# A change to a kernel

A Trainium2 kernel in raw Bass. Each change is traced through the code before it is run; then its result is given, and at the end why.

## The inputs

From the reference program:

~~~python
kernel_name = 'mk_macaron_d1_jaxref_r4_4d12ae'
~~~

The reference program's inputs, by name, type and shape:

~~~text
L0_attn_x: float32 [8, 1024, 256]
L0_attn_maa_x: float32 [256]
L0_attn_maa_w: float32 [256]
L0_attn_maa_k: float32 [256]
L0_attn_maa_v: float32 [256]
L0_attn_maa_r: float32 [256]
L0_attn_maa_g: float32 [256]
L0_attn_maa_w1: float32 [256, 160]
L0_attn_maa_w2: float32 [5, 32, 256]
L0_attn_Wr: float32 [256, 256]
L0_attn_Wk: float32 [256, 256]
L0_attn_Wv: float32 [256, 256]
L0_attn_Wo: float32 [256, 256]
L0_attn_gate_w1: float32 [256, 64]
L0_attn_gate_w2: float32 [64, 256]
L0_attn_time_decay: float32 [256]
L0_attn_decay_w1: float32 [256, 64]
L0_attn_decay_w2: float32 [64, 256]
L0_attn_u: float32 [4, 64]
L0_attn_ln_g: float32 [256]
L0_attn_ln_b: float32 [256]
L0_ffn_router_w: float32 [16, 256]
L0_ffn_router_b: float32 [16]
L0_ffn_w1: float32 [16, 256, 1024]
L0_ffn_b1: float32 [16, 1024]
L0_ffn_w2: float32 [16, 1024, 256]
L0_ffn_b2: float32 [16, 256]
~~~

## The kernel

This version passes the check below. Parts that the changes do not touch are left out, as marked.

~~~python
import concourse.bass as bass
from concourse import mybir
from contextlib import ExitStack
F32 = mybir.dt.float32
F32R = mybir.dt.float32r
U32 = mybir.dt.uint32
ALU = mybir.AluOpType
ACT = mybir.ActivationFunctionType
AX = mybir.AxisListType
P = 128
T = 8192
SEQ = 1024
D = 256
DC = D // P
E = 16
TOPK = 2
# ... lines 17 to 19 left out
NT = T // P
GQ = 4
NG = NT // GQ
GT = GQ * P
BS = 256
NB = CAP // BS
H = 4
N = 64
LEVELS = 7
# ... lines 29 to 48 left out
    def __init__(self, eng, sem, base=0):
        self.eng, self.sem, self.base, self.n = eng, sem, base, 0
# ... lines 51 to 94 left out
def route(nc, S, tag):
    with ExitStack() as ctx:
        def sb(name, shape, dt=F32):
            return ctx.enter_context(nc.sbuf_tensor(f"{tag}r_{name}", shape, dt))
        def ps(name, shape):
            return ctx.enter_context(nc.psum_tensor(f"{tag}r_{name}", shape, F32))
        def sem(name):
            return S.sem(f"{tag}_{name}")
        RING = 4
# ... lines 104 to 134 left out
        scattered = [sem(f"scattered{u}") for u in range(RING)]
# ... lines 136 to 152 left out
        with nc.Block() as block:
# ... lines 154 to 186 left out
            def _(dve):
# ... lines 188 to 208 left out
                def choose(g):
# ... lines 210 to 301 left out
            def _(pe):
                def prefix(g):
                    u = g % 2
                    pe.wait_ge(counts_ready, g + 1)
                    pe.wait_ge(seen_ready, g + 1)
                    pe.matmul(pC[u][:, :, :], S.before[:, :], cnt[u][:, :, :], start=True, stop=False)
                    for j in range(GQ - 1):
                        pe.matmul(pC[u][:, j + 1:, :], S.ones[:, :],
                                  cnt[u][:, j:j + 1, :].to_broadcast([P, GQ - 1 - j, E]), start=False, stop=False)
                    pe.matmul(pC[u][:, :, :], S.ones[:, :], seen[u][:, :].unsqueeze(1).to_broadcast([P, GQ, E]),
                              start=False, stop=True).then_inc(prefix_ready, 1)
# ... lines 313 to 338 left out
            def _(act):
                def normalise(g):
                    u = g % 2
                    act.wait_ge(shift_ready, g + 1)
                    if g >= RING:
                        act.wait_ge(scattered[g % RING], g // RING * (16 * GQ * TOPK))
                    for q in range(GQ):
                        t = act.activation(row[g % RING][:, q, 0:D], xin[g % XRING][:, q, :], ACT.Identity,
                                           bias=shift[u][:, q:q + 1], scale=rstd[u][:, q:q + 1])
                    t.then_inc(xn_ready, 1)
# ... lines 349 to 383 left out
def experts(nc, S, tag):
    with ExitStack() as ctx:
        def sb(name, shape, dt=F32):
            return ctx.enter_context(nc.sbuf_tensor(f"{tag}e_{name}", shape, dt))
        def ps(name, shape):
            return ctx.enter_context(nc.psum_tensor(f"{tag}e_{name}", shape, F32))
        def sem(name):
            return S.sem(f"{tag}_{name}")
# ... lines 392 to 395 left out
        UNITS = CAP // BS
# ... lines 397 to 409 left out
        to = [sb(f"to{m}", [P, 2], U32) for m in range(UNITS)]
# ... lines 411 to 420 left out
        turned = sem("turned")
# ... lines 422 to 453 left out
        with nc.Block() as block:
            @block.sync
            def _(sp):
                def weights(i, u, k):
# ... lines 458 to 460 left out
                    src = w1_d[e][:, k, :] if k < 2 else w2_d[e][:, (k - 2) * 4:(k - 1) * 4, :]
# ... lines 462 to 500 left out
            def _(pe):
# ... lines 502 to 534 left out
                def down(i, c):
# ... lines 536 to 542 left out
                    for q in range(SIZES[b] // P):
                        if f == 0 and q % 2 == 0 and due(ii * NU + emptied(u, b, q // 2) + 1):
                            pe.wait_ge(out_ready, ii * NU + emptied(u, b, q // 2) + 1)
                        ts = slice(q * P, (q + 1) * P)
# ... lines 547 to 634 left out
            def _(dve):
# ... lines 636 to 639 left out
                def split_x(i, u, m):
# ... lines 641 to 643 left out
                    ts = slice(m % 2 * BS, m % 2 * BS + BS)
# ... lines 645 to 665 left out
                def out(i, u, m):
# ... lines 667 to 677 left out
                    dve.tensor_tensor(ob[m][:, :, :], pO[:, banks, D:2 * D],
                                      b2[u][:, :].unsqueeze(1).to_broadcast([P, 2, D]), ALU.add).then_inc(out_part, 1)
                    dve.wait_ge(out_part, n + 1)
                    dve.tensor_tensor(ob[m][:, :, :], pO[:, banks, 0:D], ob[m][:, :, :],
                                      ALU.add).then_inc(out_ready, 1)
# ... lines 683 to 717 left out
def mix_and_route(nc, S):
    with ExitStack() as ctx:
        def sb(name, shape, dt=F32):
# ... lines 721 to 727 stand in the diff
        mv = sb("mv", [P, GQ, 2])
        rstd = [sb(f"rstd{u}", [P, GQ]) for u in range(2)]
        shift = [sb(f"shift{u}", [P, GQ]) for u in range(2)]
        xT = [sb(f"xT{u}", [P, DC, GT + 1]) for u in range(2)]
# ... lines 732 to 743 stand in the diff
        RP = [sb(f"RP{u}", [P, DC, GT]) for u in range(2)]
        KS = [sb(f"KS{u}", [P, DC, GT]) for u in range(2)]
        RU = sb("RU", [P, DC, GT])
        V = [sb(f"V{u}", [P, GQ, D]) for u in range(2)]
        G = [sb(f"G{u}", [P, GQ, D]) for u in range(2)]
        A = sb("A", [P, 2 * 2 * GQ, N])
        Af = sb("Af", [P, 2 * 2 * GQ, P])
        KR = sb("KR", [P, GQ, D])
        xn = KR
# ... lines 753 to 759 stand in the diff
        minus_half = sb("minus_half", [P, GQ * H])
        rvar = sb("rvar", [P, GQ * H])
        row = [sb(f"row{u}", [P, GQ, ROW]) for u in range(RING)]
        sidx = [sb(f"sidx{u}", [P, GQ, TOPK], U32) for u in range(RING)]
# ... lines 764 to 786 left out
        ch = sb("ch", [P, 8, DC])
        maa_w1 = sb("maa_w1", [P, DC, P + N])
        maa_w2 = sb("maa_w2", [P, D])
        maa_w2r = sb("maa_w2r", [N, D])
        Wr, Wk, Wv, Wo = (sb(n, [P, DC, D]) for n in ("Wr", "Wk", "Wv", "Wo"))
# ... lines 792 to 794 left out
        dgw2 = sb("dgw2", [P, D])
        ln_g = sb("ln_g", [P, D])
        ln_b = sb("ln_b", [P, D])
        PP = ctx.enter_context(nc.psum_tensor("m_PP", [P, 2, GT], F32))
# ... lines 799 to 803 left out
        STRIPS = [0, 4, 1, 2]
        REST = 3
# ... lines 806 to 815 left out
        x_loaded = [sem(f"x_loaded{u}") for u in range(XIN)]
        x_stored = [sem(f"x_stored{u}") for u in range(XOUT)]
# ... lines 818 to 824 left out
        rate_ready, w_ready, tot_done, rp_done, ks_done = (
            sem(n) for n in ("rate_ready", "w_ready", "tot_done", "rp_done", "ks_done"))
        prod_ready, prod_used, af_ready, av_done = (sem(n) for n in ("prod_ready", "prod_used", "af_ready", "av_done"))
        state_done, y_ready, gates_ready, yg_ready, yr_ready = (
            sem(n) for n in ("state_done", "y_ready", "gates_ready", "yg_ready", "yr_ready"))
        pt_full, pt_free = sem("pt_full"), sem("pt_free")
        full = [sem(f"full{k}") for k in range(NBK)]
        free = [sem(f"free{k}") for k in range(NBK)]
        rshift_ready, rown_ready, row_ready, dif_ready, ex_ready, counts_ready, seen_ready = (
            sem(n) for n in ("rshift_ready", "rown_ready", "row_ready", "dif_ready", "ex_ready", "counts_ready",
# ... lines 835 to 837 left out
        scattered = [sem(f"scattered{u}") for u in range(RING)]
        in_grp, out_grp = (S.acc[a][0:T, :].rearrange("(g q p) d -> g p q d", p=P, q=GQ) for a in "ab")
        STEPS = range(-2, NG + 3)
        live = lambda g: 0 <= g < NG
        tiles = lambda g: slice(g * GQ, (g + 1) * GQ)
        KRT, IN, ROUTE, YG = "KRT", "IN", "ROUTE", "YG"
        turns, fills, roots, turn_of = {}, {}, {}, [0] * NBK
        for s in STEPS:
            for name, g in ((KRT, s - 1), (ROUTE, s - 2), (IN, s + 2), (YG, s - 1)):
                if live(g):
                    turns[name, g] = len(turns)
# ... lines 849 to 862 stand in the diff
                    turn_of[k] += 1
        def hold(eng, s, n):
            if n > 0:
                eng.wait_ge(s, n)
        def bank(name, g):
            return B[fills[name, g][0]]
        def filled(eng, name, g):
            if live(g):
                k, n = fills[name, g]
                eng.wait_ge(full[k], n + 1)
        def drained(eng, name, g):
            if live(g):
                k, n = fills[name, g]
                eng.wait_ge(free[k], n + 1)
        def drains(ins, name, g):
            ins.then_inc(free[fills[name, g][0]], 1)
        def turned(eng, name, g):
            if live(g):
                eng.wait_ge(pt_full, turns[name, g] + 1)
# ... lines 882 to 884 left out
        def states(g):
            return g // 2 * 14 + g % 2 * 8
# ... lines 887 to 893 stand in the diff
        flat = lambda t: t[:, :, :].rearrange("p c t -> p (c t)")
        def split(a, l):
# ... lines 896 to 898 left out
        with nc.Block() as block:
            @block.sync
            def _(sp):
                def load(g):
                    if live(g):
                        drained(sp, "O1", g - XIN)
                        sp.dma_start(xin[g % XIN][:, :, :], in_grp[g]).then_inc(x_loaded[g % XIN], 16)
                for g in range(3):
                    load(g)
                for dst, src in loads:
                    sp.dma_start(dst, src).then_inc(weights_loaded, 16)
# ... lines 910 to 912 left out
                for g in range(NG):
                    drained(sp, "O0", g)
                    drained(sp, "O1", g)
                    sp.dma_start(out_grp[g], xout[g % XOUT][:, :, :]).then_inc(x_stored[g % XOUT], 16)
                    load(g + XIN)
                for u in range(XOUT):
                    sp.wait_ge(x_stored[u], len(range(u, NG, XOUT)) * 16)
            @block.vector
            def _(dve):
# ... lines 922 to 932 left out
                def norm_in(g):
                    dve.wait_ge(x_loaded[g % XIN], g // XIN * 16 + 16)
# ... lines 935 to 953 left out
                def centre_wv():
                    dve.wait_ge(weights_loaded, 16 * len(loads))
                    by_head = Wv[:, :, :].rearrange("p c (h n) -> p (c h) n", n=N)
                    c(dve.tensor_reduce(wv_mean[:, :], by_head, AX.X, ALU.add))
                    c.settle()
                    c(dve.tensor_scalar(wv_mean[:, :], wv_mean[:, :], 1.0 / N, None, ALU.mult))
                    c.settle()
                    dve.tensor_tensor(by_head, by_head, wv_mean[:, :].unsqueeze(2).to_broadcast([P, DC * H, N]),
# ... lines 962 to 968 stand in the diff
                    filled(dve, "LG", g - 1)
                    for k in range(DC):
                        dve.scalar_tensor_tensor(out=xxx[:, k, :], in0=xx[:, k, :], scalar=ch[:, 0, k:k + 1],
                                                 in1=x[:, k, 1:GT + 1], op0=ALU.mult,
                                                 op1=ALU.add).then_inc(xxx_ready, 1)
                def mix_in(g, m):
                    f, k = mix_of(m)
                    filled(dve, f"M{m}", g)
                    hold(dve, mixed, g * 10 + m - TMP + 1)
# ... lines 978 to 989 stand in the diff
                        hold(dve, af_ready, g * 3)
                        hold(dve, prod_used, g * 7)
# ... lines 992 to 997 left out
                    to, frm = A[:, :, :], PP[:, :, :].rearrange("p h (a n) -> p (h a) n", n=N)
# ... lines 999 to 1007 left out
                def decay_right(g, l):
                    dve.wait_ge(prod_ready, g * 8 + l + 2)
                    if l == 0:
                        dve.wait_ge(w_ready, g + 1)
# ... lines 1012 to 1027 left out
                def state(g):
# ... lines 1029 to 1032 left out
                    for q in range(chunks(g)):
                        hold(dve, state_done, states(g) + 2 * q)
                        at = g % 2 * GQ + q
                        for r in range(2):
                            dve.scalar_tensor_tensor(
                                out=St[:, at + 1, r, :], in0=St[:, at, r, :],
                                scalar=whole[g % 2][:, r * GQ + q:r * GQ + q + 1], in1=u[:, q, r, :],
                                op0=ALU.mult, op1=ALU.add).then_inc(state_done, 1)
                    dve.wait_ge(state_done, states(g) + 2 * chunks(g))
                    dve.sem_inc(free[fills["U", g][0]], 1)
                def spread(g):
                    drained(dve, "Y0", g)
                    drained(dve, "Y1", g)
# ... lines 1046 to 1048 left out
                    dve.tensor_scalar(mvar[:, :], var[:, :], 1.0 / N, 0.00064, ALU.mult, ALU.add).then_inc(var_ready, 1)
# ... lines 1050 to 1071 left out
                def choose(g):
                    u = g % 2
                    filled(dve, "L", g)
                    drains(dve.tensor_tensor(logit[:, :, :], bank("L", g)[:, 0:GQ * E].rearrange("p (q e) -> p q e", e=E),
                                             S.rb[:, :].unsqueeze(1).to_broadcast([P, GQ, E]), ALU.add), "L", g)
# ... lines 1077 to 1097 left out
                    dve.tensor_tensor(cnt[u][:, :, :], ohk[:, :, 0, :], ohk[:, :, 1, :],
                                      ALU.add).then_inc(counts_ready, 1)
                    if g + 1 < NG:
# ... lines 1101 to 1105 left out
                        dve.tensor_tensor(seen[1 - u][:, :], seen[u][:, :], sumc[:, :],
                                          ALU.add).then_inc(seen_ready, 1)
                def places(g):
# ... lines 1109 to 1112 left out
                    drains(dve.tensor_tensor(pex[:, :, :].rearrange("p (q k) e -> p q k e", k=TOPK), ohk,
                                             pC.unsqueeze(2).to_broadcast([P, GQ, TOPK, E]), ALU.mult), "C", g)
                def assign(g):
                    u, w = g % 2, g % RING
                    drained(dve, "C", g)
# ... lines 1118 to 1126 left out
                    if g >= RING:
                        dve.wait_ge(scattered[w], g // RING * (16 * GQ * TOPK))
# ... lines 1129 to 1151 left out
                def factors(g, l):
                    if live(g):
                        decay_right(g, l)
                        decay_left(g, l)
                def keep(g, n):
                    if live(g):
                        take(g, n)
# ... lines 1159 to 1169 stand in the diff
                        norm_in(X)
# ... lines 1171 to 1207 stand in the diff
                def totals(g):
                    pool.wait_ge(w_ready, g + 1)
                    for l in range(LEVELS):
# ... lines 1211 to 1217 left out
                        to = part_of[l + 1] if l + 1 < LEVELS else whole[g % 2]
                        pool.tensor_tensor(to[:, :], pieces(l)[:, :, 0], pieces(l)[:, :, 1],
                                           ALU.mult).then_inc(tot_done, 1)
                def mix_add(g, m):
                    f, k = mix_of(m)
                    drained(pool, f"M{m}", g)
                    filled(pool, last_use[f], g - 1)
                    pool.tensor_tensor(xf[f][:, k, :], tmp[m % TMP][:, :], xT[g % 2][:, k, 1:GT + 1],
                                       ALU.add).then_inc(mixed, 1)
                def root(g, m_, r_, h_, ready, done, part):
                    pool.wait_ge(ready, g + 1)
                    pool.tensor_scalar(r_[:, :], m_[:, :, 1], 1e-5, None, ALU.add).then_inc(root_part, 1)
# ... lines 1230 to 1234 left out
                def root_in(g):
                    hold(pool, xn_ready, g - 1)
                    root(g, mv, rstd[g % 2], shift[g % 2], mv_ready, shift_ready, roots[IN, g])
                def root_route(g):
                    hold(pool, rown_ready, g)
                    root(g, rmv, rrstd, rshift, rmv_ready, rshift_ready, roots[ROUTE, g])
                def root_spread(g):
# ... lines 1242 to 1254 stand in the diff
                def gate(g):
                    pool.wait_ge(y_ready, g * 2 + 2)
                    pool.wait_ge(gates_ready, g * 2 + 2)
                    pool.tensor_tensor(Y[:, :, :], Y[:, :, :], G[g % 2][:, :, :], ALU.mult).then_inc(yg_ready, 1)
                def scatter(g, qs):
# ... lines 1260 to 1263 left out
                    for q in qs:
                        if g * GQ + q < SLABS:
                            pool.wait_ge(S.emptied["b"][g * GQ + q], 16)
                        for k in range(TOPK):
                            pool.indirect_dma_start(
                                S.slots["b"][:, :], bass.IndirectOffsetOnAxis(ap=sidx[w][:, q, k:k + 1], axis=0),
                                row[w][:, q, :], None, bounds_check=E * CAP - 1,
                                oob_is_err=False).then_inc(scattered[w], 16)
# ... lines 1272 to 1279 left out
                for s in STEPS:
                    if s == -1:
                        pool.wait_ge(weights_loaded, 16 * len(loads))
# ... lines 1283 to 1309 stand in the diff
                    turned(act, name, g)
                    act.copy(to, PT[:, :, :]).then_inc(pt_free, 1)
# ... lines 1312 to 1317 stand in the diff
                    turned(act, IN, g - 1)
                    filled(act, "U", g - 3)
                    for q in range(GQ):
                        t = act.activation(xn[:, q, :], xin[g % XIN][:, q, :], ACT.Identity,
                                           bias=shift[g % 2][:, q:q + 1], scale=rstd[g % 2][:, q:q + 1])
                    t.then_inc(xn_ready, 1)
                def arrived(g):
                    hold(act, mixed, (g - 1) * 10)
                    hold(act, xxx_ready, (g - 1) * 2)
                    if g == 0:
                        act.wait_ge(cleared, 1)
                    if g % 2:
                        untied(act, IN, g - 1)
                        act.copy(xT[1][:, :, 0:1], xT[0][:, :, GT:GT + 1])
                    untie(IN, g, xT[g % 2][:, :, 1:GT + 1])
                def normalise_route(g):
                    w = g % RING
                    act.wait_ge(rshift_ready, g + 1)
                    if g >= RING:
                        act.wait_ge(scattered[w], g // RING * (16 * GQ * TOPK))
# ... lines 1338 to 1341 left out
                def outputs(g):
                    hold(act, yr_ready, g)
                    turned(act, YG, g - 1)
                    for h in range(2):
                        filled(act, f"Y{h}", g)
                        src = bank(f"Y{h}", g)[:, :].rearrange("p (a n) -> p a n", n=N)
                        at = lambda t: heads(t).rearrange("p (a h) n -> p a h n", h=2)[:, :, h, :]
                        act.copy(at(Y), src).then_inc(y_ready, 1)
                        drains(act.activation(at(Y2), src, ACT.Square), f"Y{h}", g)
                def low(g):
# ... lines 1352 to 1364 stand in the diff
                        filled(act, f"K{k}", g)
                        drains(act.copy(KS[g % 2][:, k, :], bank(f"K{k}", g)[:, :]), f"K{k}", g)
                def queries(g):
                    filled(act, "Y1", g - 2)
                    hold(act, prod_ready, (g - 1) * 8 + 1)
                    for k in range(DC):
                        filled(act, f"R{k}", g)
# ... lines 1372 to 1390 stand in the diff
                    act.activation(wl[:, :], wl[:, :], ACT.Exp).then_inc(rate_ready, 1)
                    act.wait_ge(rate_ready, g + 1)
# ... lines 1393 to 1404 stand in the diff
                def shares(g):
                    act.wait_ge(dif_ready, g + 1)
                    act.activation(ex[g % 2][:, :], dif[g % 2][:, :], ACT.Exp).then_inc(ex_ready, 1)
                for s in STEPS:
                    L, F, X, K, R = s, s + 1, s + 2, s - 1, s - 2
                    if s == -1:
                        act.wait_ge(weights_loaded, 16 * len(loads))
                    if live(K):
                        key_rows(K)
                    if live(F):
# ... lines 1415 to 1449 stand in the diff
                    k, n = fills[name, g]
                    hold(pe, free[k], n)
                    return B[k]
                def fills_up(ins, name, g):
                    ins.then_inc(full[fills[name, g][0]], 1)
                def level(g, n):
                    ks, rp = KS[g % 2], RP[g % 2] if n else RU
                    if n == 0:
                        for name in ("K0", "K1", "R0", "R1"):
                            drained(pe, name, g)
# ... lines 1460 to 1466 left out
                    for r in range(2):
                        for q in range(GQ):
                            to = slice((r * GQ + q) * N, (r * GQ + q + 1) * N)
                            for c in range(2 if n < 7 else 1):
                                ts = slice(q * P + c * N, q * P + c * N + N)
                                ss = ts if n < 7 else slice(q * P + N, q * P + P)
                                for h in range(2):
                                    rows = slice(h * N, h * N + N)
# ... lines 1475 to 1488 left out
                def turn_in(g):
                    pe.wait_ge(xn_ready, g + 1)
                    turn(IN, g, lambda q, k: xn[:, q, k * P:(k + 1) * P], by_channel)
# ... lines 1492 to 1494 left out
                def turn_out(g):
                    pe.wait_ge(yr_ready, g + 1)
                    turn(YG, g, lambda q, k: Y2[:, q, k * P:(k + 1) * P], by_channel)
                def updates(g):
                    untied(pe, KRT, g)
                    drained(pe, "V0", g)
                    drained(pe, "V1", g)
# ... lines 1502 to 1509 left out
                def inside(g):
                    pe.wait_ge(af_ready, g * 3 + 3)
                    for h in range(2):
                        b = fill(f"Y{h}", g)
                        for q in range(GQ):
                            for r in range(2):
                                cs = slice(r * P + h * N, r * P + h * N + N)
                                t = pe.matmul(b[:, q * P + r * N:q * P + r * N + N], Af[:, h * 8 + r * GQ + q, :],
                                              V[g % 2][:, q, cs], start=(q == 0 and r == 0), stop=False,
                                              skip_group_check=True)
                    t.then_inc(av_done, 1)
# ... lines 1521 to 1551 stand in the diff
                    b = {name: fill(name, g) for name in ("DW", "GW")}
                    for k in range(DC):
                        for name, w, f, o in (("DW", dw1, 0, 0), ("GW", gw1, 4, N)):
                            t = pe.matmul(b[name][o:o + N, :], w[:, k, :], xf[f][:, k, :], start=(k == 0), stop=(k == 1))
                            if k == 1:
                                fills_up(t, name, g)
                def project(g, name, w, f):
                    pe.wait_ge(mixed, g * 10 + mixes[f])
                    for a in range(DC):
                        b = fill(f"{name}{a}", g)
# ... lines 1562 to 1573 stand in the diff
                        pe.wait_ge(wv_centred, 1)
                    for a in range(2):
                        b = fill(f"V{a}", g)
                        for q in range(2):
                            for k in range(DC):
                                ts = slice((2 * a + q) * P, (2 * a + q + 1) * P)
# ... lines 1580 to 1593 stand in the diff
                        b = fill(f"O{a}", g)
                        for q in range(2):
                            for k in range(DC):
                                ts = slice((2 * a + q) * P, (2 * a + q + 1) * P)
                                t = pe.matmul(b[:, q * D:(q + 1) * D], ygT[:, k, ts], Wo[:, k, :],
# ... lines 1599 to 1608 left out
                def prefix(g):
                    u = g % 2
                    pe.wait_ge(counts_ready, g + 1)
                    pe.wait_ge(seen_ready, g + 1)
                    b = fill("C", g)[:, 0:GQ * E].rearrange("p (q e) -> p q e", e=E)
                    pe.matmul(b, S.before[:, :], cnt[u][:, :, :], start=True, stop=False)
                    for j in range(GQ - 1):
                        pe.matmul(b[:, j + 1:, :], S.ones[:, :],
                                  cnt[u][:, j:j + 1, :].to_broadcast([P, GQ - 1 - j, E]), start=False, stop=False)
                    fills_up(pe.matmul(b, S.ones[:, :], seen[u][:, :].unsqueeze(1).to_broadcast([P, GQ, E]),
                                       start=False, stop=True), "C", g)
                for s in STEPS:
                    if s == -2:
                        pe.wait_ge(weights_loaded, 16 * len(loads))
                    L, F, X, K, R = s, s + 1, s + 2, s - 1, s - 2
                    if live(L):
                        level(L, 0)
# ... lines 1626 to 1679 stand in the diff
        self.slots, self.acc, self.emptied = {}, {}, {}
    def sem(self, name):
        s = self.nc.alloc_semaphore(name=name)
        self.stage_sems.append(s)
        return s
# ... lines 1685 to 1697 left out
def program(nc, x, rwT, rb, w1, b1T, w2, b2, chvec, maa_w1, maa_w2, Wr, Wk, Wv, Wo, gw1, gw2, dw1, dw2,
            ln_g, ln_b, out):
    with ExitStack() as ctx:
        S = Shared(nc, ctx)
        def sb(name, shape, dt=F32):
            return ctx.enter_context(nc.sbuf_tensor(name, shape, dt))
# ... lines 1704 to 1724 left out
        S.before = sb("before", [P, P])
# ... lines 1726 to 1728 left out
        rows = lambda w: w.rearrange("(c p) n -> p c n", p=P)
# ... lines 1730 to 1775 left out
~~~

## The check

Each version is built for the chip and then run in the instruction-level simulator with its race detector on. The run must end, and the outputs must be finite and agree with the reference within bounds. A version can fail by a data race, a semaphore race, a deadlock, NaN or inf, wrong values, a read of memory that it has not written, or a refusal by the build. The simulator fills memory that was never written with NaN and refuses most reads of bytes that still belong to an earlier tile. The race detector takes semaphore waits and drains, with what follows from them, as order. Queue order serves between TensorE's matmuls and transposes, except in the row-tile case below; on another engine it does not order a compute instruction's write after an earlier compute instruction's read, whatever the distance. It also counts as data races, when nothing orders them, two engines on one PSUM bank and 32-partition quadrant, reads included; two matmuls from different row tiles of one tiling mode into one bank and quadrant; and two Pool instructions in which different Q7 cores both read or both write the same 16 partitions, the cores being counted from each operand's start partition. A wait on an engine's compute instruction covers its earlier compute instructions. Most reads of SBUF or PSUM bytes last written under another tensor's name are refused, padding included.

## Change 1, to the kernel above

~~~diff
--- before.py
+++ after.py
@@ -721,7 +721,7 @@
             return ctx.enter_context(nc.sbuf_tensor(f"m_{name}", shape, dt))
         def sem(name):
             return S.sem(f"m_{name}")
-        XIN, XOUT, RING = 4, 3, 4
+        XIN, XOUT, RING = 4, 3, 3
         xin = [sb(f"xin{u}", [P, GQ, D]) for u in range(XIN)]
         xout = [sb(f"xout{u}", [P, GQ, D]) for u in range(XOUT)]
         st = sb("st", [P, GQ, 6])
@@ -732,12 +732,12 @@
         xx = sb("xx", [P, DC, GT])
         xxx = sb("xxx", [P, DC, GT])
         lora = sb("lora", [P, GT])
-        lorag = sb("lorag", [N, GT])
+        lorag = sb("lorag", [N, GT // 2])
         TMP = 3
         tmp = [sb(f"tmp{j}", [P, GT]) for j in range(TMP)]
         xf = [sb(f"xf{f}", [P, DC, GT]) for f in range(5)]
-        twg = sb("twg", [P, GT])
-        wl = xx[:, :, :].rearrange("p c t -> p (c t)")
+        twg = [sb(f"twg{u}", [P, GT]) for u in range(2)]
+        wl = sb("wl", [P, DC * GT])
         W = sb("W", [P, DC * GT])
         part_of = [W] + [sb(f"tot{l}", [P, DC * GT >> l]) for l in range(1, LEVELS)]
         whole = [sb(f"whole{u}", [P, DC * GQ]) for u in range(2)]
@@ -753,7 +753,7 @@
         St = sb("St", [P, 2 * GQ, 2, N])
         Y = sb("Y", [P, GQ, D])
         Y2 = sb("Y2", [P, GQ, D])
-        Gb = sb("Gb", [P, GQ, D])
+        Gb = KR
         ygT = sb("ygT", [P, DC, GT])
         var = sb("var", [P, GQ * H])
         mvar = sb("mvar", [P, GQ * H])
@@ -849,14 +849,15 @@
             for name, g in ((ROUTE, s - 2), (IN, s + 2)):
                 if live(g):
                     roots[name, g] = 3 * len(roots) + 3
-            order = [("M8", s + 1, 0), ("M9", s + 1, 3), ("DW", s + 1, 1), ("GW", s + 1, 2),
-                     ("U", s - 1, 0), ("K0", s + 1, 3), ("K1", s + 1, 1),
-                     ("Y0", s - 1, 2), ("Y1", s - 1, 3), ("WA", s + 1, 1), ("WB", s + 1, 0),
-                     ("L", s - 2, 1), ("R0", s + 1, 0), ("R1", s + 1, 2),
-                     ("V0", s + 1, 3), ("V1", s + 1, 0), ("C", s - 2, 2),
-                     ("LA", s + 2, 1), ("LG", s + 2, 3),
-                     ("O0", s - 1, 0), ("O1", s - 1, 2), ("G0", s + 1, 1), ("G1", s + 1, 3)]
-            order += [(f"M{m}", s + 2, (0, 2, 1, 3)[m % 4]) for m in range(8)]
+            order = [("DW", s + 1, 0), ("GW", s + 1, 1), ("M4", s + 1, 2), ("M5", s + 1, 3),
+                     ("U", s - 1, 0), ("WA", s + 1, 1), ("G0", s, 2),
+                     ("K0", s + 1, 1), ("K1", s + 1, 2), ("M6", s + 1, 3), ("M7", s + 1, 0),
+                     ("WB", s + 1, 1), ("G1", s, 2), ("Y0", s - 1, 3), ("Y1", s - 1, 0),
+                     ("M8", s + 1, 1), ("M9", s + 1, 2), ("V0", s + 1, 1), ("V1", s + 1, 2),
+                     ("L", s - 2, 3), ("R0", s + 1, 0), ("R1", s + 1, 1),
+                     ("LA", s + 2, 2), ("LG", s + 2, 0), ("C", s - 2, 1),
+                     ("M0", s + 2, 2), ("M1", s + 2, 3), ("O0", s - 1, 0), ("O1", s - 1, 1),
+                     ("M2", s + 2, 2), ("M3", s + 2, 3)]
             for name, g, k in order:
                 if live(g):
                     fills[name, g] = (k, turn_of[k])
@@ -887,7 +888,7 @@
         def chunks(g):
             return GQ if g % 2 == 0 else GQ - 1
         def mix_of(m):
-            return (STRIPS[m % 4], m // 4) if m < 8 else (REST, m - 8)
+            return (STRIPS[m // 4 * 2 + m % 2], m // 2 % 2) if m < 8 else (REST, m - 8)
         last_use = {0: "DW", 4: "GW", 1: "K1", 2: "V1", 3: "R1"}
         mixes = {f: 1 + max(m for m in range(10) if mix_of(m)[0] == f) for f in range(5)}
         heads = lambda t: t[:, :, :].rearrange("p q (h n) -> p (q h) n", n=N)
@@ -962,7 +963,6 @@
                                       ALU.subtract).then_inc(wv_centred, 1)
                 def differences(g):
                     untied(dve, IN, g)
-                    hold(dve, w_ready, g)
                     x = xT[g % 2]
                     c(dve.tensor_tensor(xx[:, :, :], x[:, :, 0:GT], x[:, :, 1:GT + 1], ALU.subtract))
                     c.settle()
@@ -978,12 +978,12 @@
                     drains(dve.scalar_tensor_tensor(out=tmp[m % TMP][:, :], in0=bank(f"M{m}", g)[:, :],
                                                     scalar=ch[:, 1 + f, k:k + 1], in1=xx[:, k, :],
                                                     op0=ALU.add, op1=ALU.mult), f"M{m}", g)
-                def clamp(g):
+                def clamp(g, k):
+                    name = ("WA", "WB")[k]
                     hold(dve, w_ready, g)
-                    for k, name in enumerate(("WA", "WB")):
-                        filled(dve, name, g)
-                        drains(dve.tensor_scalar(wl[:, k * GT:(k + 1) * GT], bank(name, g)[:, :], ch[:, 6, k:k + 1],
-                                                 10.0, ALU.add, ALU.min), name, g)
+                    filled(dve, name, g)
+                    drains(dve.tensor_scalar(wl[:, k * GT:(k + 1) * GT], bank(name, g)[:, :], ch[:, 6, k:k + 1],
+                                             10.0, ALU.add, ALU.min), name, g)
                 def take(g, n):
                     dve.wait_ge(prod_ready, g * 8 + n + 1)
                     if n == 0:
@@ -1159,11 +1159,11 @@
                 for s in STEPS:
                     L, F, X, K, R, Z = s, s + 1, s + 2, s - 1, s - 2, s - 3
                     keep(L, 0)
-                    if live(F):
-                        for m in range(8, 10):
-                            mix_in(F, m)
                     if live(R):
                         norm_route(R)
+                    if live(F):
+                        for m in range(4, 6):
+                            mix_in(F, m)
                     factors(L, 0)
                     keep(L, 1)
                     if live(X):
@@ -1171,37 +1171,48 @@
                     if s == -2:
                         masks()
                         centre_wv()
+                    if live(F):
+                        clamp(F, 0)
                     factors(L, 1)
                     keep(L, 2)
                     if live(K):
                         state(K)
+                    if live(F):
+                        for m in range(6, 8):
+                            mix_in(F, m)
                     factors(L, 2)
                     keep(L, 3)
                     if live(F):
-                        clamp(F)
+                        clamp(F, 1)
                     if live(Z):
                         assign(Z)
                     factors(L, 3)
                     keep(L, 4)
-                    if live(R):
-                        choose(R)
+                    if live(F):
+                        for m in range(8, 10):
+                            mix_in(F, m)
+                    if live(X):
+                        differences(X)
                     factors(L, 4)
                     keep(L, 5)
                     if live(K):
                         spread(K)
-                    if live(X):
-                        differences(X)
+                    if live(R):
+                        choose(R)
                     factors(L, 5)
                     keep(L, 6)
                     if live(K):
                         gated(K)
+                    factors(L, 6)
                     if live(R):
                         places(R)
-                    factors(L, 6)
+                    if live(X):
+                        for m in range(2):
+                            mix_in(X, m)
                     if live(K):
                         add_out(K)
                     if live(X):
-                        for m in range(8):
+                        for m in range(2, 4):
                             mix_in(X, m)
             @block.gpsimd
             def _(pool):
@@ -1242,13 +1253,15 @@
                     pool.wait_ge(var_ready, g + 1)
                     hold(pool, yr_ready, g)
                     pool.tensor_tensor(rvar[:, :], mvar[:, :], minus_half[:, :], ALU.pow).then_inc(rvar_ready, 1)
-                def gates(g):
+                def shift_gates(g):
                     drained(pool, "G0", g)
                     drained(pool, "G1", g)
+                    filled(pool, "U", g)
+                    turned(pool, IN, g + 3)
                     hold(pool, yr_ready, g)
-                    hold(pool, yg_ready, g)
                     pool.tensor_tensor(Gb[:, :, :], G[g % 2][:, :, :], ln_b[:, :].unsqueeze(1).to_broadcast([P, GQ, D]),
                                        ALU.mult).then_inc(gates_ready, 1)
+                def scale_gates(g):
                     pool.tensor_tensor(G[g % 2][:, :, :], G[g % 2][:, :, :],
                                        ln_g[:, :].unsqueeze(1).to_broadcast([P, GQ, D]),
                                        ALU.mult).then_inc(gates_ready, 1)
@@ -1283,27 +1296,34 @@
                     L, F, X, K, R, Z = s, s + 1, s + 2, s - 1, s - 2, s - 3
                     if live(L):
                         totals(L)
+                    if live(R):
+                        root_route(R)
+                    if live(F):
+                        for m in range(4, 6):
+                            mix_add(F, m)
+                    if live(X):
+                        root_in(X)
+                    if live(F):
+                        for m in range(6, 8):
+                            mix_add(F, m)
+                    if live(K):
+                        shift_gates(K)
+                        scale_gates(K)
+                    if live(Z):
+                        scatter(Z, (0, 1))
                     if live(F):
                         for m in range(8, 10):
                             mix_add(F, m)
-                    if live(R):
-                        root_route(R)
-                    if live(X):
-                        root_in(X)
-                    if live(K):
-                        gates(K)
-                    if live(Z):
-                        scatter(Z, (0, 1))
                     if live(K):
                         gate(K)
                         root_spread(K)
                     if live(Z):
                         scatter(Z, (2, 3))
                     if live(X):
-                        for m in range(8):
+                        for m in range(4):
                             mix_add(X, m)
                 for u in range(RING):
-                    pool.wait_ge(scattered[u], NG // RING * 16 * GQ * TOPK)
+                    pool.wait_ge(scattered[u], len(range(u, NG, RING)) * 16 * GQ * TOPK)
             @block.scalar
             def _(act):
                 def untie(name, g, to):
@@ -1312,6 +1332,7 @@
                 def key_rows(g):
                     filled(act, "U", g - 1)
                     turned(act, IN, g + 2)
+                    hold(act, yr_ready, g)
                     untie(KRT, g, KR[:, :, :].rearrange("p (a q) d -> p a (q d)", a=2))
                 def normalise(g):
                     act.wait_ge(shift_ready, g + 1)
@@ -1352,13 +1373,13 @@
                     filled(act, "M9", g - 1)
                     for name, to in (("LA", lora[:, :]), ("LG", lorag[:, :])):
                         filled(act, name, g)
-                        drains(act.activation(to, bank(name, g)[0:to.shape[0], :], ACT.Tanh), name, g)
+                        drains(act.activation(to, bank(name, g)[0:to.shape[0], 0:to.shape[1]], ACT.Tanh), name, g)
                 def narrow(g):
-                    filled(act, "WB", g - 1)
-                    filled(act, "G1", g - 1)
+                    filled(act, "WB", g - 2)
+                    filled(act, "G1", g - 2)
                     for name, rows in (("DW", slice(0, N)), ("GW", slice(N, P))):
                         filled(act, name, g)
-                        drains(act.activation(twg[rows, :], bank(name, g)[rows, :], ACT.Tanh), name, g)
+                        drains(act.activation(twg[g % 2][rows, :], bank(name, g)[rows, :], ACT.Tanh), name, g)
                 def keys(g):
                     turned(act, KRT, g - 2)
                     for k in range(DC):
@@ -1372,19 +1393,19 @@
                         act.copy(RP[g % 2][:, k, :], bank(f"R{k}", g)[:, :])
                         drains(act.activation(RU[:, k, :], bank(f"R{k}", g)[:, :], ACT.Identity,
                                               scale=ch[:, 7, k:k + 1]), f"R{k}", g)
-                def rows_out(name, t, g):
-                    for a in range(2):
-                        filled(act, f"{name}{a}", g)
-                        drains(act.copy(t[g % 2][:, 2 * a:2 * a + 2, :],
-                                        bank(f"{name}{a}", g)[:, :].rearrange("p (q d) -> p q d", d=D)),
-                               f"{name}{a}", g)
+                def rows_out(name, a, t, g):
+                    filled(act, f"{name}{a}", g)
+                    drains(act.copy(t[g % 2][:, 2 * a:2 * a + 2, :],
+                                    bank(f"{name}{a}", g)[:, :].rearrange("p (q d) -> p q d", d=D)),
+                           f"{name}{a}", g)
                 def values(g):
                     hold(act, av_done, g - 1)
                     filled(act, "U", g - 2)
-                    rows_out("V", V, g)
-                def gates(g):
+                    for a in range(2):
+                        rows_out("V", a, V, g)
+                def gates(g, a):
                     hold(act, yg_ready, g - 1)
-                    rows_out("G", G, g)
+                    rows_out("G", a, G, g)
                 def decays(g):
                     drained(act, "WA", g)
                     drained(act, "WB", g)
@@ -1393,12 +1414,13 @@
                     for s in (rp_done, ks_done, tot_done):
                         hold(act, s, (g - 1) * 7 + 1)
                     act.activation(W[:, :], wl[:, :], ACT.Exp, scale=-1.0).then_inc(w_ready, 1)
-                def assemble(g):
+                def assemble_left(g):
                     act.wait_ge(prod_ready, g * 8 + 8)
                     hold(act, av_done, g)
                     if g == 0:
                         act.wait_ge(cleared, 1)
                     act.copy(Af[0:N, :, N:P], PP[0:N, :, :].rearrange("p h (a n) -> p (h a) n", n=N)).then_inc(af_ready, 1)
+                def assemble(g):
                     act.wait_ge(prod_used, g * 7 + 7)
                     act.copy(Af[0:N, :, 0:N], A[0:N, :, :]).then_inc(af_ready, 1)
                     act.copy(Af[N:P, :, N:P], A[N:P, :, :]).then_inc(af_ready, 1)
@@ -1415,35 +1437,38 @@
                         narrow(F)
                     if live(R):
                         normalise_route(R)
+                    if live(L):
+                        gates(L, 0)
                     if live(F):
                         keys(F)
+                    if live(X):
+                        normalise(X)
                     if live(R):
                         filled(act, "O1", K - 1)
                         untie(ROUTE, R, xTr[:, :, :])
+                    if live(L):
+                        gates(L, 1)
                     if live(X):
-                        normalise(X)
+                        arrived(X)
                     if live(F):
                         decays(F)
                     if live(K):
                         outputs(K)
                     if live(F):
+                        values(F)
                         queries(F)
-                    if live(X):
-                        arrived(X)
                     if live(R):
                         shares(R)
-                    if live(F):
-                        values(F)
                     if live(X):
                         low(X)
+                    if live(L):
+                        assemble_left(L)
                     if live(K):
                         filled(act, "O1", K - 1)
                         filled(act, "L", R)
                         untie(YG, K, ygT[:, :, :])
                     if live(L):
                         assemble(L)
-                    if live(F):
-                        gates(F)
             @block.tensor
             def _(pe):
                 def fill(name, g):
@@ -1521,31 +1546,47 @@
                 def across(g):
                     pe.wait_ge(rp_done, g * 7 + 7)
                     hold(pe, state_done, states(g) + 2 * (GQ - 1))
-                    for h in range(2):
-                        rows = slice(h * N, h * N + N)
-                        for q in range(GQ):
-                            for r in range(2):
+                    for q in range(GQ):
+                        for r in range(2):
+                            for h in range(2):
+                                rows = slice(h * N, h * N + N)
                                 t = pe.matmul(bank(f"Y{h}", g)[:, q * P + r * N:q * P + r * N + N],
                                               RP[g % 2][rows, r, q * P:(q + 1) * P], St[rows, g % 2 * GQ + q, r, :],
                                               start=False, stop=(q == GQ - 1 and r == 1), skip_group_check=True)
-                        fills_up(t, f"Y{h}", g)
+                                if q == GQ - 1 and r == 1:
+                                    fills_up(t, f"Y{h}", g)
                 def low(g):
                     pe.wait_ge(xxx_ready, g * 2 + 2)
-                    for name, o, n in (("LA", 0, P), ("LG", P, N)):
-                        b = fill(name, g)
-                        for k in range(DC):
-                            t = pe.matmul(b[0:n, :], maa_w1[:, k, o:o + n], xxx[:, k, :], start=(k == 0), stop=(k == 1))
-                        fills_up(t, name, g)
+                    b = fill("LA", g)
+                    for k in range(DC):
+                        t = pe.matmul(b[:, :], maa_w1[:, k, 0:P], xxx[:, k, :], start=(k == 0), stop=(k == 1))
+                    fills_up(t, "LA", g)
+                    b = fill("LG", g)
+                    for k in range(DC):
+                        for a in range(2):
+                            t = pe.matmul(b[32 * a:32 * a + 32, 0:GT // 2], maa_w1[:, k, P + 32 * a:P + 32 * a + 32],
+                                          xxx[:, k, a * GT // 2:(a + 1) * GT // 2], start=(k == 0), stop=(k == 1),
+                                          tile_position=(0, 32 * a), skip_group_check=True)
+                    fills_up(t, "LG", g)
                 def mixes_of(g, ms):
+                    drained(pe, "LA", g)
                     for m in ms:
                         f, k = mix_of(m)
-                        j = m % 4 if m < 8 else m - 8
-                        drained(pe, "LA" if m < 8 else "LG", g)
+                        j = STRIPS.index(f)
                         b = fill(f"M{m}", g)
-                        src, w = (lora, maa_w2) if m < 8 else (lorag, maa_w2r)
-                        fills_up(pe.matmul(b[:, :], w[32 * j:32 * j + 32, k * P:(k + 1) * P],
-                                           src[32 * j:32 * j + 32, :], start=True, stop=True,
+                        fills_up(pe.matmul(b[:, :], maa_w2[32 * j:32 * j + 32, k * P:(k + 1) * P],
+                                           lora[32 * j:32 * j + 32, :], start=True, stop=True,
                                            tile_position=(32 * j, 0)), f"M{m}", g)
+                def mixes_of_rest(g):
+                    drained(pe, "LG", g)
+                    for a in range(2):
+                        for k in range(DC):
+                            j = k ^ a
+                            b = bank(f"M{8 + k}", g) if a else fill(f"M{8 + k}", g)
+                            t = pe.matmul(b[:, j * GT // 2:(j + 1) * GT // 2], maa_w2r[32 * j:32 * j + 32, k * P:(k + 1) * P],
+                                          lorag[32 * j:32 * j + 32, :], start=True, stop=True, tile_position=(32 * j, 0))
+                            if a:
+                                fills_up(t, f"M{8 + k}", g)
                 def narrow(g):
                     pe.wait_ge(mixed, g * 10 + mixes[0])
                     pe.wait_ge(mixed, g * 10 + mixes[4])
@@ -1562,12 +1603,12 @@
                         for k in range(DC):
                             t = pe.matmul(b[:, :], w[:, k, a * P:(a + 1) * P], xf[f][:, k, :], start=(k == 0), stop=(k == 1))
                         fills_up(t, f"{name}{a}", g)
-                def rates(g):
+                def rate(g, k):
+                    name = ("WA", "WB")[k]
                     drained(pe, "DW", g)
-                    for k, name in enumerate(("WA", "WB")):
-                        b = fill(name, g)
-                        fills_up(pe.matmul(b[:, :], dgw2[0:N, k * P:(k + 1) * P], twg[0:N, :], start=True, stop=True),
-                                 name, g)
+                    b = fill(name, g)
+                    fills_up(pe.matmul(b[:, :], dgw2[0:N, k * P:(k + 1) * P], twg[g % 2][0:N, :], start=True, stop=True),
+                             name, g)
                 def values(g):
                     pe.wait_ge(mixed, g * 10 + mixes[2])
                     if g == 0:
@@ -1580,14 +1621,13 @@
                                 t = pe.matmul(b[:, q * D:(q + 1) * D], xf[2][:, k, ts], Wv[:, k, :],
                                               start=(k == 0), stop=(k == 1))
                         fills_up(t, f"V{a}", g)
-                def gates(g):
+                def gates(g, a):
                     drained(pe, "GW", g)
-                    for a in range(2):
-                        b = fill(f"G{a}", g)
-                        for q in range(2):
-                            ts = slice((2 * a + q) * P, (2 * a + q + 1) * P)
-                            t = pe.matmul(b[:, q * D:(q + 1) * D], twg[N:P, ts], dgw2[N:P, :], start=True, stop=True)
-                        fills_up(t, f"G{a}", g)
+                    b = fill(f"G{a}", g)
+                    for q in range(2):
+                        ts = slice((2 * a + q) * P, (2 * a + q + 1) * P)
+                        t = pe.matmul(b[:, q * D:(q + 1) * D], twg[g % 2][N:P, ts], dgw2[N:P, :], start=True, stop=True)
+                    fills_up(t, f"G{a}", g)
                 def output(g):
                     untied(pe, YG, g)
                     for a in range(2):
@@ -1626,54 +1666,61 @@
                     if live(K):
                         turn_keys(K)
                     if live(F):
-                        mixes_of(F, range(8, 10))
                         narrow(F)
+                        mixes_of(F, range(4, 6))
                     if live(L):
                         level(L, 1)
                     if live(K):
                         updates(K)
                     if live(F):
-                        project(F, "K", Wk, 1)
+                        rate(F, 0)
+                    if live(L):
+                        gates(L, 0)
                     if live(L):
                         level(L, 2)
-                    if live(K):
-                        inside(K)
                     if live(F):
-                        rates(F)
+                        project(F, "K", Wk, 1)
+                        mixes_of(F, range(6, 8))
                     if live(R):
                         turn_route(R)
                     if live(L):
                         level(L, 3)
+                    if live(F):
+                        rate(F, 1)
+                    if live(L):
+                        gates(L, 1)
+                    if live(X):
+                        turn_in(X)
+                    if live(K):
+                        inside(K)
+                    if live(L):
+                        level(L, 4)
                     if live(K):
                         across(K)
+                    if live(F):
+                        mixes_of_rest(F)
+                        values(F)
+                    if live(L):
+                        level(L, 5)
                     if live(R):
                         logits(R)
-                    if live(L):
-                        level(L, 4)
                     if live(F):
                         project(F, "R", Wr, 3)
-                    if live(X):
-                        turn_in(X)
-                    if live(L):
-                        level(L, 5)
-                    if live(F):
-                        values(F)
-                    if live(R):
-                        prefix(R)
                     if live(L):
                         level(L, 6)
                     if live(X):
                         low(X)
+                    if live(R):
+                        prefix(R)
+                    if live(L):
+                        level(L, 7)
+                    if live(X):
+                        mixes_of(X, range(0, 2))
                     if live(K):
                         turn_out(K)
-                    if live(L):
-                        level(L, 7)
-                    if live(K):
                         output(K)
-                    if live(F):
-                        gates(F)
                     if live(X):
-                        mixes_of(X, range(8))
+                        mixes_of(X, range(2, 4))
 class Shared:
     def __init__(self, nc, ctx):
         self.nc, self.ctx, self.stage_sems = nc, ctx, []
~~~

### Trace

1. The diff, hunk by hunk.
- `RING` 4 to 3: slots of `row`, `sidx` and `scattered`.
- `lorag` becomes [N, GT // 2], `twg` becomes two tiles, and `wl` its own tile instead of a view of `xx`.
- `Gb` becomes an alias of `KR`, which `xn` also aliases.
- `order`: a new bank list for `fills`, with G0/G1 moved to step s.
- `mix_of`: strips and channels renumbered for m < 8.
- `differences` loses its `w_ready` hold; `clamp` is split by k.
- DVE order: M4..M9 go in at F, only M0..M3 at X.
- Pool: `gates` is split into `shift_gates` and `scale_gates`; mix order changes; the tail wait on `scattered` is recounted.
- ACT: `key_rows` gains a `yr_ready` hold, `low` takes half the columns for LG, `narrow` uses `twg[g % 2]`, `rows_out`, `gates` and `assemble` are split, and the order changes.
- PE: `across` loops reordered, `low` column-tiled, `mixes_of_rest` new, `rate` and `gates` split, step order changed.

2. Space. GT is 512. Per partition, `lorag` saves 1024 bytes, `Gb` saves 4096 and one `row` slot saves 4·ROW·4 bytes with ROW at least D, so at least 4096. `twg` adds 2048 and `wl` adds 4096. The sum goes down, so space is no concern.

3. The ring of 3. Reuse of slot w at group g waits `g // RING * (16 * GQ * TOPK)`, which is 128 per earlier use: g = 3 waits 128 and g = 6 waits 256. The tail waits `len(range(u, NG, RING)) * 16 * GQ * TOPK`. NG is 16, giving 6, 5 and 5 uses. The old expression would have divided unevenly; the new one matches, so the counts close.

4. Do the PE fills follow the bank turns? The issue order in a step is narrow (DW, GW), M4, M5, U, WA, G0, K0, K1, M6, M7, WB, G1, Y0, Y1, M8, M9, V0, V1, L, R0, R1, LA, LG, C, M0, M1, O0, O1, M2, M3. The list `order` reads the same, with banks 0 1 2 3, 0 1 2, 1 2 3 0, 1 2 3 0, 1 2 1 2, 3 0 1, 2 0 1, 2 3 0 1 2 3. The turns of each bank agree with the issue order.

5. The new numbering of `mix_of`, `(STRIPS[m // 4 * 2 + m % 2], m // 2 % 2)` with `STRIPS = [0, 4, 1, 2]`:
- m = 0: f 0, k 0. m = 1: f 4, k 0. m = 2: f 0, k 1. m = 3: f 4, k 1.
- m = 4: f 1, k 0. m = 5: f 2, k 0. m = 6: f 1, k 1. m = 7: f 2, k 1.
- m = 8 and 9: f 3, k 0 and 1.

Hence `mixes` is {0: 3, 4: 4, 1: 7, 2: 8, 3: 10}.

6. Does each consumer on PE wait only for mixes that PE has already issued? `narrow(F)` waits `g * 10 + mixes[0]` and `g * 10 + mixes[4]`, that is 3 and 4. M0..M3 were issued at the previous step as X, so this closes. `values(F)` waits 8 and comes after M6 and M7. `project(F, "R", Wr, 3)` waits 10 and comes after `mixes_of_rest(F)`.

7. The remaining consumer is `project(F, "K", Wk, 1)`. It opens with `pe.wait_ge(mixed, g * 10 + mixes[f])`, so with f = 1 it waits for 10g + 7. The new PE order is:

`project(F, "K", Wk, 1)`
`mixes_of(F, range(6, 8))`

The seventh increment belongs to m = 6, whose matmul stands behind the wait on the same queue.

8. Could `mixed` reach 7 some other way? The one printed increment is in Pool's `mix_add`, `ALU.add).then_inc(mixed, 1)`, once per (g, m). It starts after `drained(pool, f"M{m}", g)`. That drain comes from DVE's `mix_in`, which first does `filled(dve, f"M{m}", g)`. The fill comes from the PE matmul of m. The other uses agree on ten per group: `hold(dve, mixed, g * 10 + m - TMP + 1)` and `hold(act, mixed, (g - 1) * 10)`.

9. First trip by hand. At s = -2, X = 0: PE issues M0..M3 of group 0, DVE and Pool work through them, and `mixed` reaches 4. At s = -1, F = 0: `narrow(0)` passes, M4 and M5 are issued, DVE's `mix_in` and Pool's `mix_add` carry `mixed` to 6. `rate(0, 0)` passes on the drained DW. L = -1 and K = -2 are not live, so nothing else stands before the projection. `project(0, "K", Wk, 1)` waits for `mixed` ≥ 7.

10. At that moment DVE has passed `clamp(F, 0)` at most and stops in `mix_in(0, 6)` on the fill of M6. Pool stops in `mix_add(0, 6)` on its drain. ACT stops in `keys(0)` on K0. All depend on PE. The Trainium skill's TensorE page says that only LDWEIGHTS is pulled ahead and that MATMULs stay in program order, so M6 cannot overtake the wait. The numbering cannot rescue it either: `xf[1]` channel 1 really is m = 6, and the K projection sums over both channels.

11. The row tiles in `mixes_of_rest`. With j = k ^ a the matmuls are: M8 half 0 from row tile 0, M9 half 1 from row tile 32, M8 half 1 from row tile 32, M9 half 0 from row tile 0. Bank 1 is thus written by two row tiles of one mode, with no semaphore between its two writes; bank 2 likewise. The Trainium skill's PSUM page gives such a pair as a collision, so this would be a possible data race. It stands behind the stopped projection in PE's queue, so it is not met in a run. Column tiles in `low` write quadrants 0 and 1 of bank 0 from one row tile, and their `start` clears stay apart by quadrant.

12. `across` now alternates h, but `Y0` and `Y1` lie in banks 3 and 0, so each row tile keeps its own bank. `Gb = KR` writes wait on `filled(pool, "U", g)` and `turned(pool, IN, g + 3)`, after the earlier readers of `KR` and `xn`; the next `key_rows` holds `yr_ready`. The line that computes with `Gb` is left out, so that one stays open without bearing on the result.

13. Ranking: the wait of step 7 stops every schedule at s = -1 for group 0, before the bank pair of step 11 is issued. PE waits for a mix that only its own later instruction can start. The forecast is a deadlock.

Verdict before the run: it deadlocks (chance of passing: 2 in 100).

### Result

The version deadlocked.

~~~text
DeadlockException: Deadlock detected!
simulate(): machine quiescent with 11 timeline(s) still parked — deadlock:
  Core 0: ACT waits for PE, PE waits for PL, PL waits for ACT.
  The program has branches, so an instruction said to be still to come may never run.
  Core 0: ACT is stuck at I-13795 (TensorCopy, kernel.py:1387): m_full1 (Sem158) is 2 and must be >= 3. PE I-15225 (Matmult, kernel.py:1604) would add 1, but comes 2 instructions after I-15223, where PE is stuck; 141 more instructions would add to it.
  Core 0: PE is stuck at I-15223 (EventSemaphore, just before kernel.py:1604): m_mixed (Sem140) is 6 and must be >= 7. PL I-11965 (TensorTensor, kernel.py:1236) would add 1, but PL is stuck at it; 153 more instructions would add to it.
  Core 0: PL is stuck at I-11965 (TensorTensor, kernel.py:1236): m_free3 (Sem164) is 3 and must be >= 4. ACT I-13921 (Activation, kernel.py:1371) would add 1, but comes 78 instructions after I-13795, where ACT is stuck; 92 more instructions would add to it.
  Core 0: DVE is stuck a
~~~

## Trying a fix

Step 7 found it: m_mixed is 6 of 7 at PE's K projection, whose M6 stands behind. M6 must go first. Beside it, step 11's bank pair needs a completion wait. Also, `differences` rewrites `xx` straight after `mix_in` reads it for M9, needing a wait too.

~~~diff
--- before.py
+++ after.py
@@ -826,4 +826,5 @@
             sem(n) for n in ("rate_ready", "w_ready", "tot_done", "rp_done", "ks_done"))
         prod_ready, prod_used, af_ready, av_done = (sem(n) for n in ("prod_ready", "prod_used", "af_ready", "av_done"))
+        rest_part = sem("rest_part")
         state_done, y_ready, gates_ready, yg_ready, yr_ready = (
             sem(n) for n in ("state_done", "y_ready", "gates_ready", "yg_ready", "yr_ready"))
@@ -964,4 +965,5 @@
                 def differences(g):
                     untied(dve, IN, g)
+                    drained(dve, "M9", g - 1)
                     x = xT[g % 2]
                     c(dve.tensor_tensor(xx[:, :, :], x[:, :, 0:GT], x[:, :, 1:GT + 1], ALU.subtract))
@@ -1581,4 +1583,6 @@
                     drained(pe, "LG", g)
                     for a in range(2):
+                        if a:
+                            pe.wait_ge(rest_part, g * 2 + 2)
                         for k in range(DC):
                             j = k ^ a
@@ -1588,4 +1592,6 @@
                             if a:
                                 fills_up(t, f"M{8 + k}", g)
+                            else:
+                                t.then_inc(rest_part, 1)
                 def narrow(g):
                     pe.wait_ge(mixed, g * 10 + mixes[0])
@@ -1680,6 +1686,6 @@
                         level(L, 2)
                     if live(F):
+                        mixes_of(F, range(6, 8))
                         project(F, "K", Wk, 1)
-                        mixes_of(F, range(6, 8))
                     if live(R):
                         turn_route(R)
~~~

M6 and M7 use banks 3 and 0, K0 and K1 banks 1 and 2, so the swap keeps every bank's turns; M7 waits only for U, which `state` frees without the projection. `rest_part` gains two per group, matching its wait, and DVE has issued M9's drain before waiting for it. One more semaphore is needed. The main risk is a further fault behind left-out lines, such as the use of `Gb` or the waits in `level`. Chance of passing: 76 in 100.

The patched version passed the check.

The run confirms that the patched version ends with right values and no reported race; it was not run on a chip. The swap cures the deadlock and keeps the change's split. "M7 waits only for U" is too narrow: `mixes_of` also has `drained(pe, "LA", g)`. `rest_part` makes the second halves of M8 and M9 wait until the first halves are complete. Neither that wait nor the `xx` wait was tested alone, so neither is proven.

## Why change 1 failed

The code decides the case: a wait ahead of its own producer on one in-order queue never passes. Before the change, PE issued M0 to M7 with `mixes_of(X, range(8))` one step before the K projection. A chip would hang too: the TensorE page of the Trainium skill keeps MATMULs in program order, so M6 cannot pass the wait.

The trace in hindsight. The forecast was right, and steps 7 to 9 decided it. The result confirms step 10 for ACT and Pool; DVE's place is likely, its line being cut.

Step 11's pair of row tiles in one bank was never met in a run. The patched version separates the halves with `pe.wait_ge(rest_part, g * 2 + 2)`, so its pass does not show what the check would have said without that wait.

One place was listed in step 1 and not followed. `differences` lost its `w_ready` hold and now comes right after `mix_in` of M8 and M9, which read `xx`. Queue order on DVE does not order a write after an earlier read, so a race is likely. The patched version waits with `drained(dve, "M9", g - 1)`; no run had the pair without it.

Step 12 left the reader of `Gb` open, on left-out lines. The patched version passed with `Gb = KR` unchanged.

To carry over. When a change renumbers items counted by one semaphore or reorders an engine's queue, recompute each wait's threshold and check that no increment needed to reach it depends on an instruction behind the wait on the same queue.
